# A change to a kernel

A Trainium2 kernel in raw Bass for eight cores. Each change is traced through the code before it is run; then its result is given, and at the end why.

## The inputs

From the reference program:

~~~python
kernel_name = 'mk_prb_d1_jaxref_1024_563fd7'
~~~

The reference program's inputs, by name, type and shape, before any split over the cores:

~~~text
L0_attn_x: float32 [8, 8192, 1024]
L0_attn_Wp: float32 [1024, 3072]
L0_attn_bp: float32 [3072]
L0_attn_Wu: float32 [1024, 1024]
L0_attn_bu: float32 [1024]
L0_attn_Wo: float32 [1024, 1024]
L0_attn_bo: float32 [1024]
L0_ffn_slot_init: float32 [64, 1024]
L0_ffn_w1: float32 [2048, 512]
L0_ffn_b1: float32 [512]
L0_ffn_w2: float32 [512, 64]
L0_ffn_b2: float32 [64]
L0_ffn_tau: float32 [1]
L0_ffn_Wih: float32 [3072, 1024]
L0_ffn_Whh: float32 [3072, 1024]
L0_ffn_bih: float32 [3072]
L0_ffn_bhh: float32 [3072]
L0_ffn_wq: float32 [1024, 256]
L0_ffn_bq: float32 [256]
L0_ffn_wk: float32 [1024, 256]
L0_ffn_bk: float32 [256]
L0_ffn_wv: float32 [1024, 1024]
L0_ffn_bv: float32 [1024]
L0_ffn_ln_g: float32 [1024]
L0_ffn_ln_b: float32 [1024]
L0_ffn_wvp: float32 [1024, 1024]
L0_ffn_bvp: float32 [1024]
L0_ffn_wo: float32 [1024, 1024]
L0_ffn_bo: float32 [1024]
~~~

## The kernel

This version passes the check below. Parts that the changes do not touch are left out, as marked.

~~~python
import numpy as np
import ml_dtypes
from contextlib import ExitStack
import concourse.bass as bass
import concourse.mybir as mybir
from concourse.bass_utils import run_bass_kernel_spmd
from concourse.hw_specs import get_activation_tables
def _act_set_idx(nc, funcs):
    for idx, fs in enumerate(get_activation_tables(nc.m.arch).values()):
        if all(f in fs for f in funcs):
            return idx
    raise ValueError(f"no activation table set contains {funcs}")
def _load_tab(eng, idx):
    return eng.add_instruction(mybir.InstLoadActFuncSet(
        name=eng.bass.get_next_instruction_name(),
        act_func_set_id=idx, ins=[], outs=[]))
F32 = mybir.dt.float32
BF16 = mybir.dt.bfloat16
AF = mybir.ActivationFunctionType
ALU = mybir.AluOpType
AX = mybir.AxisListType
T = 8192
TP = 512
NPH = T // TP
TPT = TP // 128
ND = 8
EPS = 1e-5
DQS = float(256 ** -0.5)
ORDER = [NPH - 2, NPH - 1] + list(range(NPH - 2))
NSPILL = NPH - 2
ROUTE = [max(12 + 6 * p, 8 * (p - 2) + 2) for p in range(NPH)]
NORM = {1: (3, 5, 6), 2: (9, 11, 12)}
# ... lines 33 to 35 left out
GH = (5, 7, 9)
NXB = 5
NYB = 5
BIAS_SEL = [((0, 6), 64), ((1, 7), 64), ((2, 8), 64), ((3, 9), 64),
# ... lines 40 to 43 left out
BIAS_ROWS = 18
CPACK = 64 + 128 + 57 + 64
BIAS_OFF = [sum(w for _, w in BIAS_SEL[:i]) for i in range(len(BIAS_SEL) + 1)]
SEMS = (
# ... lines 48 to 53 left out
    + [f"st_o{i}" for i in range(NXB)] + ["st_last"]
    + ["pe_s0T", "pe_bh", "pe_xT", "pe_h", "pe_l", "pe_slot", "pe_aT", "pe_w", "pe_k", "pe_u",
       "pe_gh", "pe_den", "pe_siT", "pe_gi", "pe_snT", "pe_qk", "pe_sc", "pe_atT", "pe_v",
       "pe_c", "pe_st", "pe_yT", "pe_svT", "pe_svw", "pe_o"]
    + ["ve_pre", "ve_s0f", "ve_smf", "ve_biash", "ve_mom", "ve_xnf", "ve_l", "ve_max8",
       "ve_alpha", "ve_b", "ve_ys", "ve_gh", "ve_den", "ve_si", "ve_sif", "ve_rz", "ve_nin",
       "ve_snew", "ve_snf", "ve_scmax", "ve_attn", "ve_atT", "ve_y", "ve_yvar", "ve_y0",
       "ve_ylnf", "ve_svT", "ve_add"]
    + ["se_tau", "se_ln", "se_rs", "se_exps", "se_hf", "se_aT", "se_g", "se_s",
       "se_rz", "se_n", "se_qk", "se_scexp", "se_v", "se_yst", "se_yrst", "se_svw"]
)
def turns(p):
    return 64 * ((p - 2) // 3 + 1)
def w_bank(g):
    return g % 4
def sync_program(sy, t, sem):
    def load_x(p):
        for h in range(2):
            if p >= 1:
                sy.wait_ge(sem["se_ln"], 4 * (p - 1) + 2 * h + 2)
            sy.dma_start(out=t.x_sl[:, h, :, :],
                         in_=t.i_x[p * TP + h * 256:p * TP + (h + 1) * 256, :]
                         .rearrange("(n p) d -> p n d", p=128)).then_inc(sem[f"ld_x{h}"], 16)
    def transpose_xn(p):
        sy.wait_ge(sem["se_ln"], 4 * p + 4)
        if p >= 3:
            sy.wait_ge(sem["pe_u"], (p - 2) * ND)
            sy.wait_ge(sem["pe_h"], (p - 2) * 4)
        for i in range(TPT):
            sy.dma_start_transpose(out=t.xn_f[:, p % 3, :, i * 128:(i + 1) * 128],
                                   in_=t.xn_tm[:, p % 3, i, :]).then_inc(sem[f"ld_xf{p % 3}"], 16)
    sy.dma_start(out=t.cpack, in_=t.i_cpack).then_inc(sem["ld_const"], 16)
    load_x(0)
    sy.wait_ge(sem["ld_wp1"], 16)
    load_x(1)
    load_x(2)
    sy.dma_start(out=t.bias_s, in_=t.i_sel).then_inc(sem["ld_rows"], 16)
    sy.dma_start(out=t.s0_h[0:64, :], in_=t.i_slot[:, 0:512]).then_inc(sem["ld_rows"], 16)
    sy.dma_start(out=t.s0_h[64:128, :], in_=t.i_slot[:, 512:1024]).then_inc(sem["ld_rows"], 16)
    for J in range(NPH * ND):
        ph, j = divmod(J, ND)
        for q in range(2, NPH):
            if NORM[q][2] == J:
                transpose_xn(q)
                if q + 1 < NPH:
                    load_x(q + 1)
        if j == ND - 1 and ph < NSPILL:
            sy.wait_ge(sem["ve_ys"], ph * ND + ND)
            sy.dma_start(out=t.d_ys[ph], in_=t.ys[:, ph % 2, :, :]).then_inc(
                sem[f"st_ys{ph % 2}"], 16)
    def load_xo(n):
        q = ORDER[n]
        for h in range(2):
            sy.dma_start(out=t.xo[n % NXB][:, 2 * h:2 * h + 2, :],
                         in_=t.i_x[q * TP + h * 256:q * TP + (h + 1) * 256, :]
                         .rearrange("(n p) d -> p n d", p=128)).then_inc(
                sem[f"ld_xo{n % NXB}"], 16)
    def load_ys(n):
        sy.dma_start(out=t.yo[n % NYB], in_=t.d_ys[ORDER[n]]).then_inc(sem[f"ld_ys{n % NYB}"], 16)
# ... lines 113 to 134 left out
def gpsimd_program(gp, t, sem):
# ... lines 136 to 141 left out
        gp.dma_start(out=t.wp[:, j], in_=t.i_wp_pk[:, j * 3072:(j + 1) * 3072]).then_inc(
            sem[f"ld_wp{j}"], 16)
    gp.wait_ge(sem["ld_wp6"], 16)
    gp.dma_start(out=t.s0_bf[0:64, :], in_=t.i_slot[:, 0:512]).then_inc(sem["ld_s0"], 16)
    gp.dma_start(out=t.s0_bf[64:128, :], in_=t.i_slot[:, 512:1024]).then_inc(sem["ld_s0"], 16)
    gp.dma_start(out=t.cw[:, 0], in_=t.i_w1s_pk.rearrange("p (k f) -> p k f", k=ND)).then_inc(
        sem["ld_w1s"], 16)
    gp.dma_start(out=t.w1t, in_=t.i_w1t_pk.rearrange("p (k f) -> p k f", k=ND)).then_inc(
        sem["ld_w1t"], 16)
    gp.dma_start(out=t.w2, in_=t.i_w2_pk.rearrange("p (k f) -> p k f", k=4)).then_inc(
        sem["ld_w2"], 16)
    gp.dma_start(out=t.bias_t[0:6, :], in_=t.i_bih.rearrange("(a b) -> a b", a=6)).then_inc(
        sem["ld_bias"], 16)
    gp.dma_start(out=t.bias_t[6:12, :], in_=t.i_bhh.rearrange("(a b) -> a b", a=6)).then_inc(
        sem["ld_bias"], 16)
    gp.dma_start(out=t.bias_t[12:14, :], in_=t.i_bv.rearrange("(a b) -> a b", a=2)).then_inc(
        sem["ld_bias"], 16)
    gp.dma_start(out=t.bias_t[14:16, :], in_=t.i_bo.rearrange("(a b) -> a b", a=2)).then_inc(
        sem["ld_bias"], 16)
    gp.dma_start(out=t.bias_t[16:18, :], in_=t.i_bof.rearrange("(a b) -> a b", a=2)).then_inc(
        sem["ld_bias"], 16)
    def jt(ap, i):
        return ap.rearrange("p (jt k f) -> p jt k f", jt=6, k=ND)[:, i]
    def pair(ap, i):
        for f in range(2):
            gp.dma_start(out=t.cw[:, f], in_=jt(ap, 2 * i + f)).then_inc(sem[f"ld_cw{f}"], 16)
# ... lines 168 to 171 left out
    gp.wait_ge(sem["ld_xf1"], turns(7))
    pair(t.i_Whh_pk, 1)
    gp.wait_ge(sem["pe_gh"], 2)
    gp.wait_ge(sem["ld_xf0"], turns(9))
    pair(t.i_Whh_pk, 2)
    gp.wait_ge(sem["pe_gh"], 3)
    gp.wait_ge(sem["ld_xf1"], turns(10))
    pair(t.i_Wih_pk, 0)
    gp.wait_ge(sem["pe_slot"], 14)
    gp.wait_ge(sem["ld_xf2"], turns(14))
    gp.dma_start(out=t.tw, in_=jt(t.i_Wih_pk, 4)).then_inc(sem["ld_tw"], 16)
    gp.wait_ge(sem["se_ln"], NPH * 4)
    gp.wait_ge(sem["ld_xf0"], turns(15))
    for i in range(2):
        gp.dma_start(out=t.xw[:, i], in_=jt(t.i_Wih_pk, 2 + i)).then_inc(sem[f"ld_xw{i}"], 16)
    gp.wait_ge(sem["pe_h"], NPH * 4)
    gp.dma_start(out=t.wqk[:, :, 0:256], in_=t.i_wq_pk.rearrange("p (k f) -> p k f", k=ND)
                 ).then_inc(sem["ld_wqk"], 16)
    gp.dma_start(out=t.wqk[:, :, 256:512], in_=t.i_wk_pk.rearrange("p (k f) -> p k f", k=ND)
                 ).then_inc(sem["ld_wqk"], 16)
    gp.wait_ge(sem["pe_u"], 14 * ND)
    gp.dma_start(out=t.xn_f[:, 1], in_=jt(t.i_Wih_pk, 5)).then_inc(sem["ld_fw"], 16)
    wv = t.i_wv_pk.rearrange("p (k f c) -> p k f c", k=ND, f=2)
    gp.wait_ge(sem["pe_slot"], 15)
    gp.dma_start(out=t.wv[0], in_=wv[:, :, 0]).then_inc(sem["ld_wv"], 16)
    gp.wait_ge(sem["pe_slot"], NPH)
    gp.dma_start(out=t.wv[1], in_=wv[:, :, 1]).then_inc(sem["ld_wv"], 16)
    gp.wait_ge(sem["pe_gi"], 3)
    gp.dma_start(out=t.wvp, in_=t.i_wvp_pk.rearrange("p (k f) -> p k f", k=ND)).then_inc(
        sem["ld_wvp"], 16)
    gp.dma_start(out=t.wo2, in_=t.i_wo2_pk.rearrange("p (k f) -> p k f", k=ND)).then_inc(
        sem["ld_wo2"], 16)
    gp.wait_ge(sem["pe_u"], 15 * ND)
    gp.dma_start(out=t.Wo, in_=t.i_Wo_pk.rearrange("p (k f) -> p k f", k=ND)).then_inc(
        sem["ld_Wo"], 16)
def tensor_program(pe, t, sem):
    W, X, S = t.bank[0:4], t.bank[5:8], t.bank[4]
    Xb = [x.bitcast(BF16) for x in X]
    def xn_transposes(p, i):
        if 4 * p + i >= 2:
            pe.wait_ge(sem["ve_xnf"], 4 * p + i - 1)
        pe.wait_ge(sem["se_ln"], 4 * p + i + 1)
        for k in range(ND):
            mm = pe.transpose(Xb[i % 2][:, k * 128:(k + 1) * 128],
                              t.xn_tm[:, p, i, k * 128:(k + 1) * 128], t.ident)
        mm.then_inc(sem["pe_xT"], 1)
    def slot_init_T():
        pe.wait_ge(sem["ld_s0"], 32)
        for c in range(4):
            mm = pe.transpose(Xb[2][:, c * 128:(c + 1) * 128], t.s0_bf[:, c * 128:(c + 1) * 128],
                              t.ident)
        mm.then_inc(sem["pe_s0T"], 1)
    def slot_mean():
        pe.wait_ge(sem["ld_w1s"], 16)
        pe.wait_ge(sem["ve_smf"], 1)
        for jh in range(4):
            for k in range(ND):
                mm = pe.matmul(X[1][:, jh:jh + 1], t.cw[:, 0, k, jh * 128:(jh + 1) * 128],
                               t.sm_fb[:, k % 4, k // 4:k // 4 + 1], start=(k == 0),
                               stop=(k == ND - 1))
        mm.then_inc(sem["pe_bh"], 1)
    def slots(p):
        pe.wait_ge(sem["ve_alpha"], p + 1)
        for i in range(TPT):
            for f in range(2):
                mm = pe.matmul(S[f * 64:(f + 1) * 64, :], t.al_bf[:, i, :],
                               t.xn_tm[:, p % 3, i, f * 512:(f + 1) * 512],
                               start=(p == 0 and i == 0), stop=(p == NPH - 1 and i == TPT - 1))
        mm.then_inc(sem["pe_slot"], 1)
        pe.wait_ge(sem["se_hf"], p * 4 + 3)
        if p in GH:
            pe.wait_ge(sem["ve_gh"], GH.index(p) + 1)
        for a in range(2):
            mm = pe.transpose(Xb[1][:, a * 128:(a + 1) * 128],
                              t.al_bf[:, 2 * a:2 * a + 2, :].rearrange("p a s -> p (a s)"),
                              t.ident)
        mm.then_inc(sem["pe_aT"], 1)
    def xn_landed(p):
        if p < 2:
            pe.wait_ge(sem["ve_xnf"], 4 * p + 4)
        else:
            pe.wait_ge(sem[f"ld_xf{p % 3}"], turns(p))
    def hidden(p, jh):
        if jh == 0:
            if p == 0:
                pe.wait_ge(sem["ld_w1t"], 16)
                pe.wait_ge(sem["ve_s0f"], 1)
            else:
                pe.wait_ge(sem["se_hf"], p * 4)
            xn_landed(p)
        elif jh == 1:
            if p >= 1:
                pe.wait_ge(sem["ve_l"], p)
        elif jh == 2:
            if p == 0:
                pe.wait_ge(sem["ve_biash"], 1)
            else:
                pe.wait_ge(sem["se_aT"], p)
        else:
            pe.wait_ge(sem["se_hf"], p * 4 + 1)
        x = (2, 0, 1, 2)[jh]
        for k in range(ND):
            mm = pe.matmul(X[x], t.w1t[:, k, jh * 128:(jh + 1) * 128], t.xn_f[:, p % 3, k, :],
                           start=(k == 0), stop=(k == ND - 1))
        mm.then_inc(sem["pe_h"], 1)
    def logits(p):
        if p == 0:
            pe.wait_ge(sem["ld_w2"], 16)
        pe.wait_ge(sem["se_hf"], p * 4 + 4)
        for i in range(TPT):
            for kh in range(4):
                mm = pe.matmul(X[0][:, i * 64:(i + 1) * 64], t.h_f[:, kh, i * 128:(i + 1) * 128],
                               t.w2[:, kh, :], start=(kh == 0), stop=(kh == 3))
        mm.then_inc(sem["pe_l"], 1)
    def gate_group(ph, j, c):
        g = ph * 24 + 3 * j + c
        if ph == 0 and c == 0:
            pe.wait_ge(sem[f"ld_wp{j}"], 16)
        if j == 0 and c == 0:
            xn_landed(ph)
        if g >= 4:
            pe.wait_ge(sem[("se_g", "se_s", "ve_b")[(g - 4) % 3]], (g - 4) // 3 + 1)
        for k in range(ND):
            mm = pe.matmul(W[w_bank(g)], t.wp[:, j].rearrange("p (c k m) -> p c k m", c=3, k=ND)[:, c, k],
                           t.xn_f[:, ph % 3, k, :], start=(k == 0), stop=(k == ND - 1))
        mm.then_inc(sem[("pe_w", "pe_k", "pe_u")[c]], 1)
    def bias(ps, which, stop=True):
        rows, w = BIAS_SEL[which]
        return pe.matmul(ps, t.bias_s[:, BIAS_OFF[which]:BIAS_OFF[which] + w], t.bias_t,
                         start=False, stop=stop)
    def slot_hidden(gate):
        pe.wait_ge(sem["se_hf"], GH[gate] * 4 + 3)
        if gate == 0:
            pe.wait_ge(sem["ld_bias"], 16 * 5)
# ... lines 306 to 316 left out
    def st_den():
        pe.wait_ge(sem["ve_den"], 1)
        pe.wait_ge(sem["ve_l"], NPH)
        pe.matmul(X[0][:, 0:1], t.pair_m, t.den, start=True, stop=True).then_inc(sem["pe_den"], 1)
    def st_si_T():
        pe.wait_ge(sem["ve_si"], 1)
        for c in range(4):
            mm = pe.transpose(Xb[1][:, c * 128:(c + 1) * 128], t.tb[:, c * 128:(c + 1) * 128], t.ident)
        mm.then_inc(sem["pe_siT"], 1)
    def st_gi(gate):
# ... lines 327 to 338 left out
        for k in range(ND):
            for f in range(2):
                mm = pe.matmul(X[gate][f * 64:(f + 1) * 64, :],
                               t.fT[:, k % 4, (k // 4) * 64:(k // 4 + 1) * 64], w[f][:, k, :],
                               start=(k == 0), stop=(k == ND - 1 and gate < 2))
        if gate == 2:
            for f in range(2):
                mm = bias(X[2][f * 64:(f + 1) * 64, :], 6 + f)
        mm.then_inc(sem["pe_gi"], 1)
    def st_snew_T():
        pe.wait_ge(sem["ve_snew"], 1)
        for c in range(4):
            mm = pe.transpose(Xb[0][:, c * 128:(c + 1) * 128], t.tb[:, c * 128:(c + 1) * 128], t.ident)
        mm.then_inc(sem["pe_snT"], 1)
    def st_qk():
        pe.wait_ge(sem["ve_snf"], 1)
        pe.wait_ge(sem["ld_wqk"], 32)
        for m in range(2):
            for dq in range(2):
                for k in range(ND):
                    mm = pe.matmul(X[1][:, m * 128 + dq * 64:m * 128 + (dq + 1) * 64],
                                   t.wqk[:, k, m * 256 + dq * 128:m * 256 + (dq + 1) * 128],
                                   t.snf[:, k % 4, (k // 4) * 64:(k // 4 + 1) * 64],
                                   start=(k == 0), stop=(k == ND - 1))
        mm.then_inc(sem["pe_qk"], 1)
    def st_scores():
        pe.wait_ge(sem["se_qk"], 1)
        for dq in range(2):
            mm = pe.matmul(X[2][0:64, 0:64], t.q_bf[:, dq, :], t.k_bf[:, dq, :],
                           start=(dq == 0), stop=(dq == 1))
        mm.then_inc(sem["pe_sc"], 1)
    def st_v():
        pe.wait_ge(sem["ld_wv"], 32)
        for k in range(ND):
            for f in range(2):
                pe.matmul(X[0][f * 64:(f + 1) * 64, :],
                          t.snf[:, k % 4, (k // 4) * 64:(k // 4 + 1) * 64],
                          t.wv[f][:, k, :], start=(k == 0), stop=False)
        for f in range(2):
            mm = bias(X[0][f * 64:(f + 1) * 64, :], 8 + f)
        mm.then_inc(sem["pe_v"], 1)
    def st_attn_T():
        pe.wait_ge(sem["ve_attn"], 1)
        pe.transpose(Xb[2][:, 0:64], t.attn[:, :, :].rearrange("p a s -> p (a s)"),
                     t.ident[0:64, 0:64]).then_inc(sem["pe_atT"], 1)
    def st_comm():
        pe.wait_ge(sem["ve_atT"], 1)
        pe.wait_ge(sem["se_v"], 1)
        pe.matmul(X[1][0:64, :], t.attnT[0:64, :], t.v_bf[0:64, :], start=True, stop=True)
        pe.matmul(X[2][64:128, :], t.attnT[64:128, :], t.v_bf[64:128, :],
                  start=True, stop=True).then_inc(sem["pe_c"], 1)
    def st_y_stats():
        pe.wait_ge(sem["se_yst"], 1)
        pe.matmul(X[0][:, 0:2], t.pair_m, t.yst, start=True, stop=True).then_inc(sem["pe_st"], 1)
    def st_y_T():
        pe.wait_ge(sem["ve_y0"], 1)
        for c in range(4):
            mm = pe.transpose(Xb[1][:, c * 128:(c + 1) * 128], t.tb[:, c * 128:(c + 1) * 128], t.ident)
        mm.then_inc(sem["pe_yT"], 1)
    def st_sv():
        pe.wait_ge(sem["ve_ylnf"], 1)
        pe.wait_ge(sem["ld_wvp"], 16)
        for f in range(ND):
            for k in range(ND):
                mm = pe.matmul(X[2][:, f * 64:(f + 1) * 64], t.wvp[:, k, f * 128:(f + 1) * 128],
                               t.fT[:, k % 4, (k // 4) * 64:(k // 4 + 1) * 64],
                               start=(k == 0), stop=(k == ND - 1))
        mm.then_inc(sem["pe_svT"], 1)
    def st_svw():
        pe.wait_ge(sem["ve_svT"], 1)
        pe.wait_ge(sem["ld_wo2"], 16)
        for k in range(ND):
            for f in range(2):
                pe.matmul(X[1 + f][f * 64:(f + 1) * 64, :], t.svT[:, k, :],
                          t.wo2[:, k, f * 512:(f + 1) * 512], start=(k == 0), stop=False)
        for f in range(2):
            mm = bias(X[1 + f][f * 64:(f + 1) * 64, :], 10 + f)
        mm.then_inc(sem["pe_svw"], 1)
    pe.wait_ge(sem["ld_const"], 16)
    for i in range(TPT):
        xn_transposes(0, i)
    for ph in range(NPH):
        for j in range(ND):
            for c in range(3):
                g, J = 3 * j + c, ph * ND + j
                gate_group(ph, j, c)
                if ph == 0 and g in (21, 22):
                    xn_transposes(1, 2 * (g - 21))
                    xn_transposes(1, 2 * (g - 21) + 1)
                if ph == 1 and g == 0:
                    slot_init_T()
                if ph == 1 and g == 6:
                    slot_mean()
                if c == 2 and J - 6 in ROUTE:
                    slots(ROUTE.index(J - 6))
                if c == 1 and J in ROUTE:
                    hidden(ROUTE.index(J), 0)
                elif c == 2 and J in ROUTE:
                    hidden(ROUTE.index(J), 1)
                elif c == 0 and J - 1 in ROUTE:
                    hidden(ROUTE.index(J - 1), 2)
                elif c == 0 and J - 2 in ROUTE:
                    hidden(ROUTE.index(J - 2), 3)
                elif c == 2 and J - 2 in ROUTE:
                    logits(ROUTE.index(J - 2))
                elif c == 0 and J - 4 in ROUTE and ROUTE.index(J - 4) in GH:
                    slot_hidden(GH.index(ROUTE.index(J - 4)))
                if ph == NPH - 2:
                    if g == 5:
                        st_den()
                    elif g == 8:
                        st_si_T()
                    elif g == 11:
                        st_gi(0)
                    elif g == 12:
                        st_gi(1)
                    elif g == 13:
                        st_gi(2)
                    elif g == 21:
# ... lines 458 to 475 left out
    def free_banks(n, i):
        if n == 0 and i == 0:
            pe.wait_ge(sem["se_s"], NPH * ND)
        if n == 0 and i == 1:
            pe.wait_ge(sem["ve_b"], NPH * ND)
        if n == 0 and i == 3:
            pe.wait_ge(sem["se_svw"], 1)
        if n >= 1:
            pe.wait_ge(sem["ve_add"], (n - 1) * TPT + i + 1)
    def ys_landed(n):
        if n == 1:
            pe.wait_ge(sem["ve_ys"], NPH * ND)
        if n >= 2:
            pe.wait_ge(sem[f"ld_ys{n % NYB}"], 16 * len(range(n % NYB if n % NYB >= 2 else n % NYB + NYB,
                                                              n + 1, NYB)))
    def out_ys(n, i, first, last):
        for k in range(ND):
            for f in range(2):
                mm = pe.matmul(t.bank[2 * i + f], t.yo[n % NYB][:, k, i * 128:(i + 1) * 128],
                               t.Wo[:, k, f * 512:(f + 1) * 512], start=(first and k == 0),
                               stop=(last and k == ND - 1))
        if last:
            mm.then_inc(sem["pe_o"], 1)
    def out_ys_halves(n, i):
        for f in range(2):
            for k in range(ND):
                mm = pe.matmul(t.bank[2 * i + f], t.yo[n % NYB][:, k, i * 128:(i + 1) * 128],
                               t.Wo[:, k, f * 512:(f + 1) * 512], start=False, stop=(k == ND - 1))
            mm.then_inc(sem["pe_o"], 1)
    def out_slots(n, a, first):
        q = ORDER[n]
        for f in range(2):
            for b in range(2):
                mm = pe.matmul(t.bank[4 * a + 2 * b + f],
                               t.alT[b * 64:(b + 1) * 64, (2 * q + a) * 128:(2 * q + a + 1) * 128],
                               t.svw[b * 64:(b + 1) * 64, f * 512:(f + 1) * 512],
                               start=first, stop=not first)
                if f == 1 and not first:
                    mm.then_inc(sem["pe_o"], 1)
    pe.wait_ge(sem["ld_Wo"], 16)
# ... lines 516 to 543 left out
def vector_program(ve, t, sem):
    W, X, S = t.bank[0:4], t.bank[5:8], t.bank[4]
    Xb = [x.bitcast(BF16) for x in X]
    def stats(q, i):
        ve.wait_ge(sem[f"ld_x{i // 2}"], 16 * (q + 1))
        for c in range(2):
            ve.bn_stats(t.bn[:, i, c, :], t.x_sl[:, i // 2, i % 2, c * 512:(c + 1) * 512])
        ve.drain()
        ve.bn_aggr(t.mv[:, i, :], t.bn[:, i, :, :].rearrange("p c s -> p (c s)"))
    def moments(q, i0, i1):
        if q >= 1:
            ve.wait_ge(sem["se_rs"], q + 1)
        ve.drain()
        ve.tensor_scalar(t.nm[:, i0:i1], t.mv[:, i0:i1, 0], -1.0, None, ALU.mult)
        ve.tensor_scalar(t.vv[:, i0:i1], t.mv[:, i0:i1, 1], EPS, None, ALU.add).then_inc(
            sem["ve_mom"], 1)
    def xn_feature(p, i):
        ve.wait_ge(sem["pe_xT"], 4 * p + i + 1)
        ve.tensor_copy(t.xn_f[:, p, :, i * 128:(i + 1) * 128],
                       Xb[i % 2].rearrange("p (k n) -> p k n", k=ND)).then_inc(sem["ve_xnf"], 1)
    def constants():
        ve.wait_ge(sem["se_tau"], 1)
        ve.wait_ge(sem["ld_const"], 16)
        ve.tensor_scalar(t.invc, t.invc, 0.1, None, ALU.add)
        ve.tensor_scalar(t.bpk2, t.bpk2, -2.0, None, ALU.mult)
        ve.tensor_scalar(t.bq_c, t.bq_c, DQS, None, ALU.mult)
        ve.drain()
        ve.reciprocal(t.invc, t.invc)
        ve.drain()
        ve.tensor_scalar(t.b2_b, t.b2_b, t.invc, None, ALU.mult).then_inc(sem["ve_pre"], 1)
    def slot_mean():
        ve.wait_ge(sem["pe_s0T"], 1)
        ve.tensor_copy(t.s0f.rearrange("p c s -> p (c s)"), Xb[2][:, 0:512]).then_inc(
            sem["ve_s0f"], 1)
        ve.drain()
        ve.reduce_sum(t.sm_f, t.s0f.rearrange("p c (h s) -> p c h s", h=2), axis=AX.X)
        ve.drain()
        ve.tensor_scalar(t.sm_fb, t.sm_f, 1.0 / 64.0, None, ALU.mult).then_inc(sem["ve_smf"], 1)
    def hidden_bias():
        ve.wait_ge(sem["pe_bh"], 1)
        ve.tensor_add(t.bias_h, X[1][:, 0:4], t.b1_c).then_inc(sem["ve_biash"], 1)
    def top8(p):
        ve.wait_ge(sem["pe_l"], p + 1)
        ve.scalar_tensor_tensor(t.l_sb, X[0][:, 0:TPT * 64].rearrange("p (i s) -> p i s", i=TPT),
                                t.invc, t.b2_b[:, None, :].to_broadcast([128, TPT, 64]),
                                ALU.mult, ALU.add).then_inc(sem["ve_l"], 1)
        ve.drain()
        for i in range(TPT):
            ve.max(out=t.m18[:, i, :], in_=t.l_sb[:, i, :])
        ve.drain()
        ve.tensor_scalar(t.m1n, t.m18[:, :, 0], -1.0, None, ALU.mult).then_inc(sem["ve_max8"], 1)
    def alpha(p):
        ve.wait_ge(sem["se_exps"], p + 1)
        if p >= 1:
            ve.wait_ge(sem["pe_aT"], p)
        for i in range(TPT):
            ve.scalar_tensor_tensor(t.e_al[:, i, :], t.l_sb[:, i, :], t.m18[:, i, 7:8],
                                    t.e_al[:, i, :], ALU.is_ge, ALU.mult)
        ve.drain()
        ve.reduce_sum(t.alns, t.e_al, axis=AX.X)
        ve.drain()
        ve.reciprocal(t.alns, t.alns)
        ve.drain()
        for i in range(TPT):
            al = ve.tensor_scalar(t.al_bf[:, i, :], t.e_al[:, i, :], t.alns[:, i:i + 1], None,
                                  ALU.mult)
        al.then_inc(sem["ve_alpha"], 1)
    def recurrence(ph, j):
        g = ph * 24 + 3 * j + 2
        ve.wait_ge(sem["se_s"], ph * ND + j + 1)
        ve.drain()
        ve.scalar_tensor_tensor(t.a_sb, t.g_sb[:, j % 2, :], -2.0, t.s2_sb[:, j % 2, :],
                                ALU.mult, ALU.mult)
        ve.wait_ge(sem["pe_u"], ph * ND + j + 1)
        ve.scalar_tensor_tensor(t.b_sb, W[w_bank(g)], t.bu_c[:, j:j + 1], t.g_sb[:, j % 2, :],
                                ALU.add, ALU.mult).then_inc(sem["ve_b"], 1)
        ve.drain()
        ve.tensor_scalar(t.a_sb, t.a_sb, 1.0, None, ALU.add)
        if j == 0 and 2 <= ph and ph - 2 < NSPILL:
            ve.wait_ge(sem[f"st_ys{ph % 2}"], 16 * (ph // 2))
        ve.drain()
        ve.tensor_tensor_scan(t.ys[:, ph % 2, j, :], t.a_sb, t.b_sb,
                              0.0 if ph == 0 else t.ys[:, (ph - 1) % 2, j, TP - 1:TP],
                              ALU.mult, ALU.add).then_inc(sem["ve_ys"], 1)
    def gh_copy(gate):
        ve.wait_ge(sem["pe_gh"], gate + 1)
        ve.tensor_copy(t.gh[:, gate, :], X[1]).then_inc(sem["ve_gh"], 1)
    def st_den():
        ve.wait_ge(sem["se_aT"], NPH)
        ve.reduce_sum(t.den, t.den_p, axis=AX.X).then_inc(sem["ve_den"], 1)
    def st_si():
        ve.wait_ge(sem["pe_den"], 1)
        ve.tensor_scalar(t.den_r, X[0][:, 0:1], 1e-8, None, ALU.add)
        ve.drain()
        ve.reciprocal(t.den_r, t.den_r)
        ve.wait_ge(sem["pe_slot"], NPH)
        ve.drain()
        ve.tensor_scalar(t.tb, S, t.den_r, None, ALU.mult).then_inc(sem["ve_si"], 1)
    def st_si_f():
        ve.wait_ge(sem["pe_siT"], 1)
        ve.tensor_copy(t.fT.rearrange("p c s -> p (c s)"), Xb[1][:, 0:512]).then_inc(
            sem["ve_sif"], 1)
    def st_rz(gate):
        ve.wait_ge(sem["pe_gi"], gate + 1)
        ve.tensor_add(t.rz[:, gate, :], X[gate], t.gh[:, gate, :]).then_inc(sem["ve_rz"], 1)
    def st_n():
        ve.wait_ge(sem["se_rz"], 1)
        ve.tensor_mul(t.rz[:, 0, :], t.rz[:, 0, :], t.gh[:, 2, :])
        ve.wait_ge(sem["pe_gi"], 3)
        ve.drain()
        ve.tensor_add(t.rz[:, 0, :], t.rz[:, 0, :], X[2]).then_inc(sem["ve_nin"], 1)
    def st_snew():
        ve.wait_ge(sem["se_n"], 1)
        ve.wait_ge(sem["ld_rows"], 16 * 3)
        ve.tensor_sub(t.snew, t.s0_h, t.n_g)
        ve.drain()
        ve.tensor_mul(t.snew, t.snew, t.rz[:, 1, :])
        ve.drain()
        ve.tensor_add(t.snew, t.snew, t.n_g)
        ve.drain()
        ve.tensor_copy(t.tb, t.snew).then_inc(sem["ve_snew"], 1)
    def st_snew_f():
        ve.wait_ge(sem["pe_snT"], 1)
        ve.tensor_copy(t.snf.rearrange("p c s -> p (c s)"), Xb[0][:, 0:512]).then_inc(
            sem["ve_snf"], 1)
    def st_max():
        ve.wait_ge(sem["pe_sc"], 1)
        ve.reduce_max(t.scm, X[2][0:64, 0:64], axis=AX.X)
        ve.drain()
        ve.tensor_scalar(t.scm, t.scm, -1.0, None, ALU.mult).then_inc(sem["ve_scmax"], 1)
    def st_attn():
        ve.wait_ge(sem["se_scexp"], 1)
        ve.reciprocal(t.scs, t.scs)
        ve.drain()
        ve.tensor_scalar(t.attn[:, 0, :], t.sc, t.scs, None, ALU.mult)
        ve.tensor_scalar(t.attn[:, 1, :], t.sc, t.scs, None, ALU.mult).then_inc(sem["ve_attn"], 1)
    def st_attn_T():
        ve.wait_ge(sem["pe_atT"], 1)
        ve.tensor_copy(t.attnT, Xb[2][:, 0:64]).then_inc(sem["ve_atT"], 1)
    def st_y():
        ve.wait_ge(sem["pe_c"], 1)
        ve.tensor_add(t.snew[0:64, :], X[1][0:64, :], t.snew[0:64, :])
        ve.tensor_add(t.snew[64:128, :], X[2][64:128, :], t.snew[64:128, :]).then_inc(
            sem["ve_y"], 1)
    def st_var():
        ve.wait_ge(sem["pe_st"], 1)
        ve.tensor_scalar(t.ymu, X[0][:, 0:1], 1.0 / 1024.0, None, ALU.mult)
        ve.tensor_scalar(t.yvar, X[0][:, 1:2], 1.0 / 1024.0, EPS, ALU.mult, ALU.add)
        ve.drain()
        ve.tensor_mul(t.ytmp, t.ymu, t.ymu)
        ve.drain()
        ve.tensor_sub(t.yvar, t.yvar, t.ytmp).then_inc(sem["ve_yvar"], 1)
    def st_y0():
        ve.wait_ge(sem["se_yrst"], 1)
        ve.scalar_tensor_tensor(t.ymu, t.ymu, -1.0, t.yrst, ALU.mult, ALU.mult)
        ve.drain()
        ve.tensor_scalar(t.tb, t.snew, t.yrst, t.ymu, ALU.mult, ALU.add).then_inc(sem["ve_y0"], 1)
    def st_y_f():
        ve.wait_ge(sem["pe_yT"], 1)
        for k in range(ND):
            c, h = k % 4, k // 4
            yl = ve.tensor_scalar(t.fT[:, c, h * 64:(h + 1) * 64],
                                  Xb[1][:, c * 128 + h * 64:c * 128 + (h + 1) * 64],
                                  t.lng_c[:, k:k + 1], t.lnb_c[:, k:k + 1], ALU.mult, ALU.add)
        yl.then_inc(sem["ve_ylnf"], 1)
    def st_sv():
        ve.wait_ge(sem["pe_svT"], 1)
        for f in range(ND):
            sv = ve.tensor_scalar(t.svT[:, f, :], X[2][:, f * 64:(f + 1) * 64],
                                  t.bvp_c[:, f:f + 1], None, ALU.add)
        sv.then_inc(sem["ve_svT"], 1)
    for h in range(2):
# ... lines 716 to 722 left out
    for ph in range(NPH):
        for j in range(ND):
            J = ph * ND + j
# ... lines 726 to 734 left out
            if J == 10:
                hidden_bias()
            if J - 2 in ROUTE:
                top8(ROUTE.index(J - 2))
            if J - 4 in ROUTE:
                alpha(ROUTE.index(J - 4))
                if ROUTE.index(J - 4) in GH:
                    gh_copy(GH.index(ROUTE.index(J - 4)))
            for q in range(1, NPH):
                if NORM[q][0] == J:
# ... lines 745 to 782 left out
    for n in range(NPH):
        for i in range(TPT):
            if i == 0:
                ve.wait_ge(sem[f"ld_xo{n % NXB}"], 32 * (n // NXB + 1))
            ve.wait_ge(sem["pe_o"], n * TPT + i + 1)
            if n == NPH - 1 and i == TPT - 1:
                break
            ve.tensor_add(t.xo[n % NXB][:, i, :], t.pair[i], t.xo[n % NXB][:, i, :]).then_inc(
                sem["ve_add"], 1)
    for f in range(2):
        ve.wait_ge(sem["pe_o"], NPH * TPT + f)
        ve.tensor_add(t.xo[n % NXB][:, i, f * 512:(f + 1) * 512], t.bank[2 * i + f],
                      t.xo[n % NXB][:, i, f * 512:(f + 1) * 512]).then_inc(sem["ve_add"], 1)
def scalar_program(se, t, sem, cfg):
    TAB_LNEXP, TAB_SIG, TAB_GELU = cfg["tab_lnexp"], cfg["tab_sig"], cfg["tab_gelu"]
    W, X, S = t.bank[0:4], t.bank[5:8], t.bank[4]
    Xb = [x.bitcast(BF16) for x in X]
    def rstd(q, i0, i1):
        se.wait_ge(sem["ve_mom"], q + 2 if q >= 1 else i1 // 2)
        if q >= 1:
            se.drain()
        se.activation(t.lv[:, i0:i1], t.vv[:, i0:i1], AF.Ln)
        se.drain()
        se.activation(t.sr[:, i0:i1], t.lv[:, i0:i1], AF.Exp, scale=-0.5)
        se.drain()
        for i in range(i0, i1):
            rs = se.activation(t.smrn[:, i:i + 1], t.nm[:, i:i + 1], AF.Identity,
                               scale=t.sr[:, i:i + 1])
        rs.then_inc(sem["se_rs"], 1)
    def normalize(q, i0, i1):
        if q >= 3:
            se.wait_ge(sem["pe_slot"], q - 2)
        se.drain()
        for i in range(i0, i1):
            se.activation(t.xn_tm[:, q % 3, i, :], t.x_sl[:, i // 2, i % 2, :], AF.Identity,
                          bias=t.smrn[:, i:i + 1], scale=t.sr[:, i:i + 1]).then_inc(
                sem["se_ln"], 1)
    def exps(p):
        se.wait_ge(sem["ve_max8"], p + 1)
        if p >= 1:
            se.wait_ge(sem["ve_alpha"], p)
        for i in range(TPT):
            ex = se.activation(t.e_al[:, i, :], t.l_sb[:, i, :], AF.Exp, bias=t.m1n[:, i:i + 1])
        ex.then_inc(sem["se_exps"], 1)
    def gelu(p):
        _load_tab(se, TAB_GELU)
        for jh, x in enumerate((2, 0, 1, 2)):
            se.wait_ge(sem["pe_h"], p * 4 + jh + 1)
            if jh == 0:
                if p == 0:
                    se.wait_ge(sem["ve_biash"], 1)
                else:
                    se.wait_ge(sem["pe_l"], p)
            se.activation(t.h_f[:, jh, :], X[x], AF.Gelu, bias=t.bias_h[:, jh:jh + 1]).then_inc(
                sem["se_hf"], 1)
        _load_tab(se, TAB_SIG)
    def alpha_T(p):
        se.wait_ge(sem["pe_aT"], p + 1)
        se.activation(t.alT[:, 2 * p * 128:(2 * p + 2) * 128], Xb[1][:, 0:256], AF.Identity,
                      accum_out=t.den_p[:, p:p + 1]).then_inc(sem["se_aT"], 1)
    def gates(ph, j):
        g = ph * 24 + 3 * j
        if g == 0:
            se.wait_ge(sem["ve_pre"], 1)
        se.wait_ge(sem["pe_w"], ph * ND + j + 1)
        if g >= 6:
            se.wait_ge(sem["ve_b"], ph * ND + j - 1)
        se.activation(t.g_sb[:, j % 2, :], W[w_bank(g)], AF.Sigmoid, bias=t.bpw[:, j:j + 1]
                      ).then_inc(sem["se_g"], 1)
        se.wait_ge(sem["pe_k"], ph * ND + j + 1)
        se.activation(t.s2_sb[:, j % 2, :], W[w_bank(g + 1)], AF.Sigmoid,
                      bias=t.bpk2[:, j:j + 1], scale=-2.0).then_inc(sem["se_s"], 1)
    def st_rz():
        se.wait_ge(sem["ve_rz"], 2)
        se.activation(t.rz[:, :, :], t.rz[:, :, :], AF.Sigmoid).then_inc(sem["se_rz"], 1)
    def st_n():
        se.wait_ge(sem["ve_nin"], 1)
        se.activation(t.n_g, t.rz[:, 0, :], AF.Tanh).then_inc(sem["se_n"], 1)
    def st_qk():
        se.wait_ge(sem["pe_qk"], 1)
        for dq in range(2):
            se.activation(t.q_bf[:, dq, :], X[1][:, dq * 64:(dq + 1) * 64], AF.Identity,
                          bias=t.bq_c[:, dq:dq + 1], scale=DQS)
            kk = se.activation(t.k_bf[:, dq, :], X[1][:, 128 + dq * 64:128 + (dq + 1) * 64],
                               AF.Identity, bias=t.bk_c[:, dq:dq + 1])
        kk.then_inc(sem["se_qk"], 1)
    def st_exp():
        se.wait_ge(sem["ve_scmax"], 1)
        _load_tab(se, TAB_LNEXP)
        se.activation(t.sc, X[2][0:64, 0:64], AF.Exp, bias=t.scm, accum_out=t.scs).then_inc(
            sem["se_scexp"], 1)
        _load_tab(se, TAB_SIG)
    def st_v():
        se.wait_ge(sem["pe_v"], 1)
        se.activation(t.v_bf, X[0], AF.Identity).then_inc(sem["se_v"], 1)
    def st_y_stats():
        se.wait_ge(sem["ve_y"], 1)
        se.activation(t.dump, t.snew, AF.Identity, accum_out=t.yst[:, 0:1])
        se.drain()
        se.activation(t.dump, t.snew, AF.Square, accum_out=t.yst[:, 1:2]).then_inc(
            sem["se_yst"], 1)
    def st_y_rstd():
        se.wait_ge(sem["ve_yvar"], 1)
        _load_tab(se, TAB_LNEXP)
        se.activation(t.ytmp, t.yvar, AF.Ln)
        se.drain()
        se.activation(t.yrst, t.ytmp, AF.Exp, scale=-0.5).then_inc(sem["se_yrst"], 1)
        _load_tab(se, TAB_SIG)
    def st_svw():
        se.wait_ge(sem["pe_svw"], 1)
        for b in range(2):
            for f in range(2):
                sw = se.activation(t.svw[b * 64:(b + 1) * 64, f * 512:(f + 1) * 512],
                                   X[1 + f][f * 64:(f + 1) * 64, :], AF.Identity)
        sw.then_inc(sem["se_svw"], 1)
    _load_tab(se, TAB_SIG)
    se.wait_ge(sem["ld_const"], 16)
    se.activation(t.invc, t.tau_b, AF.Abs).then_inc(sem["se_tau"], 1)
    _load_tab(se, TAB_LNEXP)
    for h in range(2):
        rstd(0, 2 * h, 2 * h + 2)
        normalize(0, 2 * h, 2 * h + 2)
    _load_tab(se, TAB_SIG)
    for ph in range(NPH):
        for j in range(ND):
            J = ph * ND + j
            gates(ph, j)
            if J - 6 in ROUTE:
                alpha_T(ROUTE.index(J - 6))
            if J - 1 in ROUTE:
                gelu(ROUTE.index(J - 1))
            new_exps = J - 4 in ROUTE
            new_rstd = [q for q in NORM if NORM[q][1] == J]
            if new_exps or new_rstd:
                _load_tab(se, TAB_LNEXP)
                if new_exps:
                    exps(ROUTE.index(J - 4))
                for q in new_rstd:
                    rstd(q, 0, TPT)
                _load_tab(se, TAB_SIG)
            for q in range(1, NPH):
                if NORM[q][2] == J:
                    normalize(q, 0, TPT)
            if ph == NPH - 2:
                if j == 5:
                    st_rz()
                    st_n()
            if ph == NPH - 1:
                if j == 0:
                    st_qk()
                elif j == 1:
                    st_exp()
                    st_v()
# ... lines 936 to 940 left out
    for n in range(NPH):
        for i in range(TPT):
            se.wait_ge(sem["ve_add"], n * TPT + i + 1)
            if n == NPH - 1 and i == TPT - 1:
                break
            se.dma_start(out=t.o_out[ORDER[n] * TP + i * 128:ORDER[n] * TP + (i + 1) * 128, :],
# ... lines 947 to 949 left out
        se.dma_start(out=t.o_out[ORDER[n] * TP + i * 128:ORDER[n] * TP + (i + 1) * 128,
                                 f * 512:(f + 1) * 512],
                     in_=t.xo[n % NXB][:, i, f * 512:(f + 1) * 512]).then_inc(sem["st_last"], 16)
class Tensors:
    pass
def build_nc():
    nc = bass.Bass("TRN2", target_bir_lowering=False)
    cfg = {
        "tab_lnexp": _act_set_idx(nc, {AF.Ln, AF.Exp, AF.Identity, AF.Square}),
        "tab_sig": _act_set_idx(nc, {AF.Sigmoid, AF.Tanh, AF.Identity, AF.Square, AF.Abs}),
        "tab_gelu": _act_set_idx(nc, {AF.Gelu, AF.Identity}),
    }
    t = Tensors()
    def din(name, shape, dtype=F32):
        return nc.dram_tensor(name, shape, dtype, kind="ExternalInput").ap()
# ... lines 965 to 978 left out
    t.i_wv_pk = din("wv_pk", [128, 8 * 1024])
    t.i_bv = din("bv", [1024])
    t.i_wvp_pk = din("wvp_pk", [128, 8 * 1024])
    t.i_wo2_pk = din("wo2_pk", [128, 8 * 1024])
    t.i_bof = din("bof", [1024])
    t.i_cpack = din("cpack", [128, CPACK])
    t.i_sel = din("bias_sel", [BIAS_ROWS, BIAS_OFF[-1]], BF16)
    t.o_out = nc.dram_tensor("out", [T, 1024], F32, kind="ExternalOutput").ap()
    d_ys = nc.dram_tensor("ys_out", [NSPILL, 128, ND, TP], BF16, kind="Internal").ap()
    t.d_ys = [d_ys[i] for i in range(NSPILL)]
    size = {F32: 4, BF16: 2}
    place = {"next": 16512}
    def at(name, shape, dtype, offset):
        return nc.alloc_sbuf_tensor_at("sb_" + name, shape, dtype, offset=offset)
    def region(nbytes):
        off = place["next"]
        place["next"] = off + (nbytes + 31) // 32 * 32
        return off
    def new(name, shape, dtype):
        n = size[dtype]
        for s in shape[1:]:
            n *= s
        return at(name, shape, dtype, region(n))
    r_wp = region(49152)
    r_w1t = region(8192)
    r_tm = region(24576)
    r_xr = region(16384)
    r_cw = region(16384)
    r_xf = region(24576)
    r_hf = region(4096)
    t.wp = at("wp", [128, ND, 3072], BF16, r_wp)
    t.w1t = at("w1t", [128, ND, 512], BF16, r_w1t)[:]
    t.wqk = at("wqk", [128, ND, 512], BF16, r_w1t)
    t.xn_tm = at("xn_tm", [128, 3, TPT, 1024], BF16, r_tm)
    t.tw = at("tw", [128, ND, 512], BF16, r_tm + 8192)[:]
    t.wv = [at("wv0", [128, ND, 512], BF16, r_tm + 16384)[:],
            at("wv1", [128, ND, 512], BF16, r_tm)[:]]
    t.x_sl = at("x_sl", [128, 2, 2, 1024], F32, r_xr)
    t.xw = at("xw", [128, 2, ND, 512], BF16, r_xr)
    t.wo2 = at("wo2", [128, ND, 1024], BF16, r_xr)[:]
    t.cw = at("cw", [128, 2, ND, 512], BF16, r_cw)
    t.wvp = at("wvp", [128, ND, 1024], BF16, r_cw)[:]
    t.xn_f = at("xn_f", [128, 3, ND, TP], BF16, r_xf)
    t.Wo = at("Wo", [128, ND, 1024], BF16, r_xf + 8192)[:]
    t.h_f = at("h_f", [128, 4, TP], BF16, r_hf)
    t.v_bf = at("v_bf", [128, 512], BF16, r_hf)[:]
    t.svT = at("svT", [128, ND, 64], BF16, r_hf + 1024)
    t.ys = new("ys", [128, 2, ND, TP], BF16)
    t.xo = [at("xo0", [128, TPT, 1024], F32, r_tm)[:]]
    t.xo += [at(f"xo{i + 1}", [128, TPT, 1024], F32, r_wp + 16384 * i)[:] for i in range(3)]
    t.xo += [at("xo4", [128, TPT, 1024], F32, r_xr)[:]]
    t.yo = [t.ys[:, 0], t.ys[:, 1]] + [at(f"yo{i}", [128, ND, TP], BF16, off)[:] for i, off in
                                       enumerate((r_cw, r_cw + 8192, r_tm + 16384))]
    t.g_sb = new("g_sb", [128, 2, TP], F32)
    t.s2_sb = new("s2_sb", [128, 2, TP], F32)
    t.a_sb = new("a_sb", [128, TP], F32)[:]
    t.b_sb = new("b_sb", [128, TP], F32)[:]
    r_al = region(2048)
    t.l_sb = at("l_sb", [128, TPT, 64], F32, r_al)[:]
    t.e_al = at("e_al", [128, TPT, 64], F32, r_al + 1024)[:]
    t.n_g = at("n_g", [128, 512], F32, r_al)[:]
    t.dump = at("dump", [128, 512], BF16, r_al)[:]
    t.al_bf = new("al_bf", [128, TPT, 64], BF16)[:]
    t.alT = new("alT", [128, T // 2], BF16)
    t.svw = new("svw", [128, 1024], BF16)
    t.gh = new("gh", [128, 3, 512], F32)
    t.rz = new("rz", [128, 2, 512], F32)
    t.snew = new("snew", [128, 512], F32)[:]
    t.s0_h = new("s0_h", [128, 512], F32)[:]
    t.s0f = new("s0f", [128, 4, 128], BF16)[:]
    t.tb = new("tb", [128, 512], BF16)[:]
    t.s0_bf = t.tb
    t.fT = new("fT", [128, 4, 128], BF16)[:]
    t.snf = new("snf", [128, 4, 128], BF16)[:]
    t.w2 = new("w2", [128, 4, 64], BF16)[:]
    t.bias_s = new("bias_s", [BIAS_ROWS, BIAS_OFF[-1]], BF16)[:]
    t.bias_t = new("bias_t", [BIAS_ROWS, 512], BF16)[:]
    t.q_bf = new("q_bf", [128, 2, 64], BF16)
    t.k_bf = new("k_bf", [128, 2, 64], BF16)
    t.sc = new("sc", [64, 64], F32)[:]
    t.attn = new("attn", [64, 2, 64], BF16)
    t.attnT = new("attnT", [128, 64], BF16)[:]
    t.m18 = new("m18", [128, TPT, 8], F32)[:]
    t.den_p = new("den_p", [128, NPH], F32)[:]
    cols = new("cols", [128, 448], F32)
    t.cpack = cols[:, 0:CPACK]
    used = [0]
    def col(name, n, p=128):
        used[0] += n
        return cols[0:p, used[0] - n:used[0]]
    t.ident = col("ident", 64).bitcast(BF16)
    t.pair_m = col("pair_m", 128)
    t.bpw = col("bpw", 8)
    t.bpk2 = col("bpk2", 8)
# ... lines 1073 to 1089 left out
    t.mv = col("mv", TPT * 2).rearrange("p (i s) -> p i s", i=TPT)
    t.alns = col("alns", TPT)
    t.sr = col("sr", TPT)
    t.smrn = col("smrn", TPT)
# ... lines 1094 to 1102 left out
    t.sm_f = col("sm_f", 8).rearrange("p (c h) -> p c h", c=4)
    t.sm_fb = new("sm_fb", [128, 4, 2], BF16)[:]
    assert place["next"] <= 229344, place["next"]
    with ExitStack() as ctx:
        ps = [ctx.enter_context(nc.psum_tensor(f"ps{i}", [128, 1024], F32)) for i in range(4)]
        t.pair = [p[:, :] for p in ps]
        t.bank = [ps[b // 2][:, (b % 2) * 512:(b % 2 + 1) * 512] for b in range(8)]
        sem = {name: ctx.enter_context(nc.semaphore(name)) for name in SEMS}
        with nc.Block() as block:
            @block.sync
            def _(eng):
                sync_program(eng, t, sem)
            @block.gpsimd
            def _(eng):
                gpsimd_program(eng, t, sem)
            @block.tensor
            def _(eng):
                tensor_program(eng, t, sem)
            @block.vector
            def _(eng):
                vector_program(eng, t, sem)
            @block.scalar
            def _(eng):
                scalar_program(eng, t, sem, cfg)
    return nc
def make_in_maps(inputs, n_cores=8):
    x = np.ascontiguousarray(np.asarray(inputs["L0_attn_x"], dtype=np.float32))
    def f32(v):
        return np.ascontiguousarray(np.asarray(inputs[v], np.float32))
    def pk(a, k):
        return np.ascontiguousarray(
            a.reshape(k, 128, -1).transpose(1, 0, 2).reshape(128, -1))
    def cpk(a, k):
        return np.ascontiguousarray(a.reshape(k, 128).T)
    def jtpk(a):
        return np.ascontiguousarray(
            a.reshape(8, 128, 6, 512).transpose(1, 2, 0, 3).reshape(128, -1))
# ... lines 1140 to 1148 left out
    words = [np.eye(128, dtype=ml_dtypes.bfloat16).view(np.float32),
             np.tile(np.eye(64, dtype=np.float32), (2, 2)),
# ... lines 1151 to 1177 left out
def kernel(**inputs):
    nc = build_nc()
    res = run_bass_kernel_spmd(nc, make_in_maps(inputs), core_ids=list(range(8)))
    out = np.stack([r["out"] for r in res.results], axis=0)
    return out.astype(np.float32)
~~~

## The check

Each version is built for the chip and then run in the instruction-level simulator with its race detector on. The run must end, and the outputs must be finite and agree with the reference within bounds. A version can fail by a data race, a semaphore race, a deadlock, NaN or inf, wrong values, a read of memory that it has not written, or a refusal by the build. The simulator fills memory that was never written with NaN and refuses most reads of bytes that still belong to an earlier tile.

## Change 1, to the kernel above

~~~diff
--- before.py
+++ after.py
@@ -81,7 +81,7 @@
             sy.wait_ge(sem["pe_h"], (p - 2) * 4)
         for i in range(TPT):
             sy.dma_start_transpose(out=t.xn_f[:, p % 3, :, i * 128:(i + 1) * 128],
-                                   in_=t.xn_tm[:, p % 3, i, :]).then_inc(sem[f"ld_xf{p % 3}"], 16)
+                                   in_=t.xn_tm[:, p % 4, i, :]).then_inc(sem[f"ld_xf{p % 3}"], 16)
     sy.dma_start(out=t.cpack, in_=t.i_cpack).then_inc(sem["ld_const"], 16)
     load_x(0)
     sy.wait_ge(sem["ld_wp1"], 16)
@@ -194,7 +194,7 @@
     wv = t.i_wv_pk.rearrange("p (k f c) -> p k f c", k=ND, f=2)
     gp.wait_ge(sem["pe_slot"], 15)
     gp.dma_start(out=t.wv[0], in_=wv[:, :, 0]).then_inc(sem["ld_wv"], 16)
-    gp.wait_ge(sem["pe_slot"], NPH)
+    gp.wait_ge(sem["pe_slot"], 13)
     gp.dma_start(out=t.wv[1], in_=wv[:, :, 1]).then_inc(sem["ld_wv"], 16)
     gp.wait_ge(sem["pe_gi"], 3)
     gp.dma_start(out=t.wvp, in_=t.i_wvp_pk.rearrange("p (k f) -> p k f", k=ND)).then_inc(
@@ -232,20 +232,22 @@
         mm.then_inc(sem["pe_bh"], 1)
     def slots(p):
         pe.wait_ge(sem["ve_alpha"], p + 1)
-        for i in range(TPT):
-            for f in range(2):
-                mm = pe.matmul(S[f * 64:(f + 1) * 64, :], t.al_bf[:, i, :],
-                               t.xn_tm[:, p % 3, i, f * 512:(f + 1) * 512],
-                               start=(p == 0 and i == 0), stop=(p == NPH - 1 and i == TPT - 1))
-        mm.then_inc(sem["pe_slot"], 1)
+        for r in (p - 1, p):
+            for i in range(TPT):
+                for f in range(2):
+                    mm = pe.matmul(S[f * 64:(f + 1) * 64, :], t.al_bf[:, r % 2, i, :],
+                                   t.xn_tm[:, r % 4, i, f * 512:(f + 1) * 512],
+                                   start=(r == 0 and i == 0), stop=(r == NPH - 1 and i == TPT - 1))
+            mm.then_inc(sem["pe_slot"], 1)
         pe.wait_ge(sem["se_hf"], p * 4 + 3)
         if p in GH:
             pe.wait_ge(sem["ve_gh"], GH.index(p) + 1)
-        for a in range(2):
-            mm = pe.transpose(Xb[1][:, a * 128:(a + 1) * 128],
-                              t.al_bf[:, 2 * a:2 * a + 2, :].rearrange("p a s -> p (a s)"),
-                              t.ident)
-        mm.then_inc(sem["pe_aT"], 1)
+        for r in (p - 1, p):
+            for a in range(2):
+                mm = pe.transpose(Xb[1][:, (2 * (r % 2) + a) * 128:(2 * (r % 2) + a + 1) * 128],
+                                  t.al_bf[:, r % 2, 2 * a:2 * a + 2, :].rearrange("p a s -> p (a s)"),
+                                  t.ident)
+            mm.then_inc(sem["pe_aT"], 1)
     def xn_landed(p):
         if p < 2:
             pe.wait_ge(sem["ve_xnf"], 4 * p + 4)
@@ -265,8 +267,10 @@
         elif jh == 2:
             if p == 0:
                 pe.wait_ge(sem["ve_biash"], 1)
+            elif p >= 2:
+                pe.wait_ge(sem["se_aT"], p // 2 * 2)
             else:
-                pe.wait_ge(sem["se_aT"], p)
+                pe.wait_ge(sem["se_hf"], 3)
         else:
             pe.wait_ge(sem["se_hf"], p * 4 + 1)
         x = (2, 0, 1, 2)[jh]
@@ -429,7 +433,7 @@
                     slot_init_T()
                 if ph == 1 and g == 6:
                     slot_mean()
-                if c == 2 and J - 6 in ROUTE:
+                if c == 2 and J - 6 in ROUTE and ROUTE.index(J - 6) % 2 == 1:
                     slots(ROUTE.index(J - 6))
                 if c == 1 and J in ROUTE:
                     hidden(ROUTE.index(J), 0)
@@ -594,8 +598,8 @@
         ve.tensor_scalar(t.m1n, t.m18[:, :, 0], -1.0, None, ALU.mult).then_inc(sem["ve_max8"], 1)
     def alpha(p):
         ve.wait_ge(sem["se_exps"], p + 1)
-        if p >= 1:
-            ve.wait_ge(sem["pe_aT"], p)
+        if p >= 2:
+            ve.wait_ge(sem["pe_aT"], p - 1)
         for i in range(TPT):
             ve.scalar_tensor_tensor(t.e_al[:, i, :], t.l_sb[:, i, :], t.m18[:, i, 7:8],
                                     t.e_al[:, i, :], ALU.is_ge, ALU.mult)
@@ -605,7 +609,7 @@
         ve.reciprocal(t.alns, t.alns)
         ve.drain()
         for i in range(TPT):
-            al = ve.tensor_scalar(t.al_bf[:, i, :], t.e_al[:, i, :], t.alns[:, i:i + 1], None,
+            al = ve.tensor_scalar(t.al_bf[:, p % 2, i, :], t.e_al[:, i, :], t.alns[:, i:i + 1], None,
                                   ALU.mult)
         al.then_inc(sem["ve_alpha"], 1)
     def recurrence(ph, j):
@@ -810,11 +814,11 @@
                                scale=t.sr[:, i:i + 1])
         rs.then_inc(sem["se_rs"], 1)
     def normalize(q, i0, i1):
-        if q >= 3:
-            se.wait_ge(sem["pe_slot"], q - 2)
+        if q >= 4:
+            se.wait_ge(sem["pe_slot"], q - 3)
         se.drain()
         for i in range(i0, i1):
-            se.activation(t.xn_tm[:, q % 3, i, :], t.x_sl[:, i // 2, i % 2, :], AF.Identity,
+            se.activation(t.xn_tm[:, q % 4, i, :], t.x_sl[:, i // 2, i % 2, :], AF.Identity,
                           bias=t.smrn[:, i:i + 1], scale=t.sr[:, i:i + 1]).then_inc(
                 sem["se_ln"], 1)
     def exps(p):
@@ -837,8 +841,9 @@
                 sem["se_hf"], 1)
         _load_tab(se, TAB_SIG)
     def alpha_T(p):
-        se.wait_ge(sem["pe_aT"], p + 1)
-        se.activation(t.alT[:, 2 * p * 128:(2 * p + 2) * 128], Xb[1][:, 0:256], AF.Identity,
+        se.wait_ge(sem["pe_aT"], p // 2 * 2 + 2)
+        se.activation(t.alT[:, 2 * p * 128:(2 * p + 2) * 128],
+                      Xb[1][:, p % 2 * 256:(p % 2 + 1) * 256], AF.Identity,
                       accum_out=t.den_p[:, p:p + 1]).then_inc(sem["se_aT"], 1)
     def gates(ph, j):
         g = ph * 24 + 3 * j
@@ -907,7 +912,8 @@
         for j in range(ND):
             J = ph * ND + j
             gates(ph, j)
-            if J - 6 in ROUTE:
+            if J - 6 in ROUTE and ROUTE.index(J - 6) % 2 == 1:
+                alpha_T(ROUTE.index(J - 6) - 1)
                 alpha_T(ROUTE.index(J - 6))
             if J - 1 in ROUTE:
                 gelu(ROUTE.index(J - 1))
@@ -1001,7 +1007,7 @@
         return at(name, shape, dtype, region(n))
     r_wp = region(49152)
     r_w1t = region(8192)
-    r_tm = region(24576)
+    r_tm = region(32768)
     r_xr = region(16384)
     r_cw = region(16384)
     r_xf = region(24576)
@@ -1009,7 +1015,7 @@
     t.wp = at("wp", [128, ND, 3072], BF16, r_wp)
     t.w1t = at("w1t", [128, ND, 512], BF16, r_w1t)[:]
     t.wqk = at("wqk", [128, ND, 512], BF16, r_w1t)
-    t.xn_tm = at("xn_tm", [128, 3, TPT, 1024], BF16, r_tm)
+    t.xn_tm = at("xn_tm", [128, 4, TPT, 1024], BF16, r_tm)
     t.tw = at("tw", [128, ND, 512], BF16, r_tm + 8192)[:]
     t.wv = [at("wv0", [128, ND, 512], BF16, r_tm + 16384)[:],
             at("wv1", [128, ND, 512], BF16, r_tm)[:]]
@@ -1038,13 +1044,14 @@
     t.e_al = at("e_al", [128, TPT, 64], F32, r_al + 1024)[:]
     t.n_g = at("n_g", [128, 512], F32, r_al)[:]
     t.dump = at("dump", [128, 512], BF16, r_al)[:]
-    t.al_bf = new("al_bf", [128, TPT, 64], BF16)[:]
+    t.al_bf = new("al_bf", [128, 2, TPT, 64], BF16)
     t.alT = new("alT", [128, T // 2], BF16)
-    t.svw = new("svw", [128, 1024], BF16)
+    r_sw = region(2048)
+    t.s0_h = at("s0_h", [128, 512], F32, r_sw)[:]
+    t.svw = at("svw", [128, 1024], BF16, r_sw)
     t.gh = new("gh", [128, 3, 512], F32)
-    t.rz = new("rz", [128, 2, 512], F32)
+    t.rz = at("rz", [128, 2, 512], F32, r_hf)
     t.snew = new("snew", [128, 512], F32)[:]
-    t.s0_h = new("s0_h", [128, 512], F32)[:]
     t.s0f = new("s0f", [128, 4, 128], BF16)[:]
     t.tb = new("tb", [128, 512], BF16)[:]
     t.s0_bf = t.tb
~~~

### Trace

1. Inventory, in diff order.
 - `transpose_xn`: source index `p % 3` becomes `p % 4`.
 - gpsimd: the wait before `t.wv[1]` drops from `NPH` to 13.
 - `slots`: loops over `r in (p - 1, p)`, with `al_bf` slot `r % 2`, `xn_tm` slot `r % 4`, and four transposes into X[1] columns 0..511.
 - `hidden` jh 2: new `se_aT` threshold; p=1 waits `se_hf` 3.
 - The tensor loop calls `slots` for odd p only.
 - `alpha`: waits `pe_aT` p-1 from p=2; writes slot `p % 2`.
 - `normalize`: waits `pe_slot` q-3 from q=4; slot `q % 4`.
 - `alpha_T`: new wait and source columns; called twice on odd p.
 - Memory: `r_tm` 32768, `xn_tm` four slots, `al_bf` two; `s0_h` and `svw` share `r_sw`; `rz` moves onto `r_hf`.

2. Schedule. `ROUTE` is 12, 18, 24, 30, 36, 42, 48, 54, 60, 66, 72, 78, 84, 90, 98, 106. So `slots(1)` runs at J=24, `slots(3)` at 36, `slots(13)` at 96 and `slots(15)` at 112. `pe_slot` rises one per r, reaching 2, 4, ..., 16 after these calls, in the old order of r. S starts only at r=0, i=0 and stops at r=15, i=3, so the sum over all sixteen pieces is kept.

3. Can `normalize(q)` overwrite a slot still in use? Slot q%4 last held q-4. `pe_slot >= q-3` means r=q-4 has finished its matmuls. The DMA transpose of q-4 also reads that slot, but `hidden(q-4,0)` waited `xn_landed` before the PE reached those `slots`, so its full count had arrived. For 0 and 1 the PE's own transposes came earlier in its queue. At q=3 slot 3 is fresh, so no wait is needed. Last trip: q=15 writes slot 3 after r=11. The reuse is ordered.

4. Does the later arrival of even pieces deadlock ACT? For even q, q-4 is even and is done inside `slots(q-3)`, the same call that supplied the old threshold q-2. For odd q, q-4 is odd and belongs to the earlier `slots(q-4)`. The `NORM` entries for q above 2 are left out, but no normalize waits for a later PE point than it did. No cycle comes from here.

5. `al_bf` reuse. `alpha(p)` runs at `ROUTE[p]+4` and overwrites slot p%2, used by p-2. `pe_aT >= p-1` marks the transposes of r=p-2, which follow the matmuls of that r in the PE queue. alpha(2) at J=28 needs 1, given at J=24. alpha(3) at 34 needs 2, also J=24. alpha(4) at 40 needs 3, from `slots(3)` at 36, whose own need, `ve_alpha` 4, was met at 34. alpha(14) at 102 needs 13, from J=96. alpha(15) at 110 needs 14. Every producer comes earlier, and `slots(p)` waiting `ve_alpha` p+1 covers both slots.

6. Bank X[1]. Four bf16 transposes of 128 columns take 512 elements, 1024 bytes of the 2 KiB bank. Does ACT read the bank while the PE still writes the second pair? `alpha_T(0)` and `alpha_T(1)` both wait `p // 2 * 2 + 2` = 2, hence after both. The Trainium skill's PSUM page warns that two engines on one bank and quadrant collide even at disjoint columns; waiting for 2 rather than 1 avoids exactly that.

7. The next PE write to X[1] is `hidden(p,2)` at `ROUTE[p]+1`. For p=2 it is at J=25, after `slots(1)` at J=24, and waits `se_aT` 2. For p=3, J=31, it waits 2, and `slots(3)` is still ahead at 36. For p=4, J=37, it waits 4. For p=14, J=99, it waits 14 (`slots(13)` was at 96); p=15 waits 14 with `slots(15)` at 112. p=1 follows no alpha transposes, and `hidden(1,0)` already waited `se_hf` 4.
 In the other direction, `slots` waits `se_hf` 4p+3, so gelu(p) has finished with X[1]. `GH` is 5, 7, 9, all odd, so the `ve_gh` waits survive with their calls. After `slots(15)`, `st_si_T` reaches X[1] through `ve_si`, `pe_den` and `ve_den`, which waited `se_aT` 16.

8. ACT pairing. At J=24 it runs gates(24), then both alpha_T. The PE's `slots(1)` needs `ve_alpha` 2 from J=22 and `se_hf` 7 from gelu(1) at J=19, both earlier on their engines. `den_p` keeps one column per p and `alT` its ranges, so the tail's `2 * q + a` blocks still match.

9. Aliases in `r_tm`. p=12..15 end in slots 0..3. `wv1` covers slot 0, needing r=12, `pe_slot` 13. `tw` covers slot 1 and waits 14; `wv0` covers slot 2 and waits 15. The 13 is a weaker threshold, yet it follows a wait for 15 in gpsimd order. `pe_slot` 15 now comes at J=112 rather than 104, but the `tw`, `xw`, `wqk` and `fw` transfers precede that wait, and `slots(15)` needs no `wv`. The tail users `xo0` (slots 0, 1) and `yo4` (slot 2) keep their addresses; their waits lie in left-out `sync_program` lines. No tail user covers slot 3.

10. `rz` on `r_hf`: 4096 bytes, the same as `h_f`. Last `h_f` reader is `logits(15)` at J=108. VectorE first writes `rz` after `pe_gi` 1, from `st_gi(0)` at g=11 of phase 14, J=115, later in the PE queue; matmuls complete in program order. Then `v_bf` covers bytes 0..1023, inside `rz[:, 0]`, last read by the Tanh. `st_v` waits `pe_v`, which follows `ve_snf`, `pe_snT`, `ve_snew`, `se_n`. `svT` covers bytes 1024..2047, also in `rz[:, 0]`, and is written far later. `rz[:, 1]` begins at 2048 and meets neither. This alias is ordered.

11. `s0_h` and `svw`, 2048 bytes each. `s0_h` is last read by `tensor_sub` in `st_snew`; `svw` is written after `pe_svw`, which follows `ve_svT`, thus after `ve_snew`. `ld_rows` 48 still guards the read.

12. Space. From 16512: through `r_hf` 168064; `ys` 184448; through `r_al` 198784; `al_bf` 199808; `alT` 208000; `r_sw` 210048; `gh` 216192; `snew` 218240; `s0f`, `tb`, `fT`, `snf` 222336; `w2` 222848. `bias_s` widths are partly left out; indices 0..11 are used, and twelve of 64 give 1536: 224384. `bias_t` 225408; `q_bf` through `den_p` 226752; `cols` 228544; `sm_fb` 228576. The limit is 229344, leaving 768 bytes, room for six further 64-wide columns.

13. Operands: `al_bf` is now a handle, indexed down to `[128, 64]` or `[128, 2, 64]` before use, contiguous and merged as before. The PSUM read at column 256 starts on an element boundary.

14. Weighing. Every changed wait covers its reused bytes, and each producer precedes its consumer on all engines. The riskiest access is `rz` written over `h_f`, closed by `ve.wait_ge(sem["pe_gi"], gate + 1)` behind `logits(15)`. What remains uncertain is the left-out `BIAS_SEL` widths and tail waits. The forecast is that the version passes.

Verdict before the run: it passes the check (chance of passing: 90 in 100).

### Result

The version passed the check. It also gave the right result on a Trainium2 chip.

## Why change 1 passed

A near version failed with a data race:

~~~text
PsumBankConflict: PSUM bank conflict (core 0): Activation READ(ps3) and the earlier PE WRITE(ps3) both use PSUM bank 6, partitions 0-31, and nothing orders them: the earlier instruction is PE instruction #824 and engine Activation is only synchronized with PE instructions through #822.
Prior Instruction I-1383 :  PE Matmult out=[dt.bfloat16@ps3_set+384:[[2048, 128], [1, 128]]] in=[dt.bfloat16@sb_cols_98_set:[[896, 128], [1, 128]], dt.bfloat16@sb_al_bf_77_set+384:[[512, 128], [1, 128]]] start_tensor_calc=True stop_tensor_calc=True is_transpose=True tile_size=(128, 128) tile_position=(0, 0)  update:S[pe_aT]++1
[cut]
~~~

From that version to this one:

~~~diff
--- before.py
+++ after.py
@@ -842,5 +842,5 @@
         _load_tab(se, TAB_SIG)
     def alpha_T(p):
-        se.wait_ge(sem["pe_aT"], p + 1)
+        se.wait_ge(sem["pe_aT"], p // 2 * 2 + 2)
         se.activation(t.alT[:, 2 * p * 128:(2 * p + 2) * 128],
                       Xb[1][:, p % 2 * 256:(p % 2 + 1) * 256], AF.Identity,
~~~

The easiest place to break was PSUM bank 6, `X[1]`. `slots` now writes four alpha transposes there for two pieces in a row, `for r in (p - 1, p)`, and each piece raises `pe_aT` by one. With a wait for its own piece's increment alone, `alpha_T` for the even piece could read columns 0 to 255 while the odd piece's transposes are still filling columns 256 to 511.

The passing line `se.wait_ge(sem["pe_aT"], p // 2 * 2 + 2)` makes both reads wait for both increments.

The near version kept `p + 1`, which for an even p is met after the first pair. Its message fits: PE #824 writes `ps3_set+384` from `sb_al_bf_77_set+384`, which is slot 1, a=1, the last transpose of the odd piece, while Activation is synchronized only through #822. The reader's name is cut, but the one line that differs gives another value only for an even p, so the reader is `alpha_T` for an even p.

The deciding rule comes from the message and from the Trainium skill's PSUM page: two engines may not use one bank and quadrant at once, and disjoint columns do not help. On a chip that page gives a collision error and wrong read data; no chip run of the near version is shown.

In the other direction, `hidden` jh 2 waits, from p = 2 on, for `se_aT` at `p // 2 * 2` before it rewrites the bank.

The trace in hindsight. The forecast was right. Step 6 decided it: it named the even reader, the shared bank and the wait for 2 rather than 1. The wait for 1 is the near version's fault; the passing version does not have it.

The byte sum recounts to 228576 against 229344, 768 free, and the route, semaphore and slot numbers hold.

Step 12 rested on left-out `BIAS_SEL` widths (a guess of twelve at 64), step 4 noted left-out `NORM` entries that its argument did not need, and step 9 left the tail waits in `sync_program` open. The simulator pass settles the space and the build, and shows no race or deadlock there in simulation; the right result on the chip was reported separately.

To carry over. When a change batches two producers into one PSUM bank and splits the reads by columns, check that the first read waits for the last write to that bank, not merely for the write of its own columns.
